# A change to a kernel

A Trainium2 kernel in raw Bass. Each change is traced through the code before it is run; then its result is given, and at the end why.

## The inputs

From the reference program:

~~~python
kernel_name = 'mk_gnn_resnorm_d2_gnn_r64_5e73b3'
~~~

The reference program's inputs, by name, type and shape:

~~~text
x: float32 [100000, 256]
src: int32 [25000]
dst: int32 [25000]
edge_attr_16: float32 [25000, 16]
edge_attr_4: float32 [25000, 4]
edge_weight: float32 [25000]
L1_gnn_W_up0: float32 [64, 64]
L1_gnn_W_up1: float32 [64, 64]
L1_gnn_M1: float32 [16, 64]
L1_gnn_M2: float32 [64, 64]
L1_gnn_M3: float32 [64, 64]
L1_gnn_M4: float32 [64, 256]
L1_gnn_W_lin0: float32 [64, 64]
L1_gnn_W_lin1: float32 [64, 64]
L1_gnn_Wsc0: float32 [64, 64]
L1_gnn_Wsc1: float32 [64, 64]
L1_gnn_Wc0: float32 [64, 5]
L1_gnn_Wc1: float32 [64, 4]
L1_gnn_WB0: float32 [64, 64]
L1_gnn_WB1: float32 [64, 64]
L1_gnn_gamma0: float32 [64]
L1_gnn_beta0: float32 [64]
L1_gnn_gamma1: float32 [64]
~~~

## The kernel

This version passes the check below. Parts that the changes do not touch are left out, as marked.

~~~python
from contextlib import ExitStack
import numpy as np
import concourse.bass as bass
import concourse.mybir as mybir
f32 = mybir.dt.float32
i32 = mybir.dt.int32
ALU = mybir.AluOpType
ACT = mybir.ActivationFunctionType
P = 128
D = 256
C = 64
TILES = 4
# ... lines 13 to 32 left out
def tensors(nc, ctx, shapes):
# ... lines 34 to 43 left out
    t.gram = sb("gram", [P, 1 + 2 * P])
# ... lines 45 to 50 left out
    t.hidden = sb("hidden", [P, n_pairs, P])
# ... lines 52 to 61 left out
    t.last = sb("last", [P, 2 * n_pairs])
    t.put = sb("put", [P, 2 * n_pairs], i32)
    return t
def prepare(nc, d, t):
    n_pairs = t.pairs
    COLS = 2 * n_pairs
    with ExitStack() as ctx:
# ... lines 69 to 115 left out
        with nc.Block() as block:
# ... lines 117 to 172 left out
            def _(act):
# ... lines 174 to 178 left out
                def silus(p, u):
                    for n, out in enumerate((hid1[:, u % 2, :], hid2[:, u % 2, :], t.hidden[:, p, :])):
# ... lines 181 to 476 left out
def node_stats(nc, d, t):
# ... lines 478 to 480 left out
    with ExitStack() as ctx:
# ... lines 482 to 503 left out
        with nc.Block() as block:
# ... lines 505 to 522 left out
            def _(pe):
# ... lines 524 to 532 left out
                def gram(c, u, start=False, stop=False):
# ... lines 534 to 541 left out
                for c in range(SLOTS):
                    products(c, c, 0, c >= 2)
                    if c >= 2:
                        gram(c - 2, c - 2, start=c == 2)
                with pe.Fori(1, n // SLOTS) as it:
                    for u in range(SLOTS):
                        products(it * SLOTS + u, u, it)
                        gram(it * SLOTS + u - 2, (u - 2) % SLOTS)
                gram(n - 2, (n - 2) % SLOTS)
                gram(n - 1, (n - 1) % SLOTS, stop=True)
# ... lines 552 to 565 left out
            def _(v):
# ... lines 567 to 570 left out
                    v.wait_ge(s_std, c + 1)
                    v.reciprocal(inv[:, u, :], std[:, u, :]).then_inc(s_r, 1)
                    v.wait_ge(s_r, c * 5 + 2)
                    v.tensor_tensor(near[:, u, :], inv[:, u, :], var[:, u, :], ALU.mult).then_inc(s_r, 1)
                    v.wait_ge(s_r, c * 5 + 3)
                    v.scalar_tensor_tensor(corr[:, u, :], near[:, u, :], -0.5, inv[:, u, :], ALU.mult, ALU.mult)\
                        .then_inc(s_r, 1)
                    v.wait_ge(s_r, c * 5 + 4)
                    v.scalar_tensor_tensor(t.rstd1[:, bass.ds(c * TILES, TILES)], corr[:, u, :], 1.5, inv[:, u, :],
                                           ALU.add, ALU.mult).then_inc(s_r, 1)
                    v.wait_ge(s_r, c * 5 + 5)
                    for i in range(TILES):
                        last = v.tensor_scalar(h[:, u, i, 1:1 + D], y[:, u % 2, i, :],
                                               t.rstd1[:, bass.ds(c * TILES + i, 1)], None, ALU.mult)
                    last.then_inc(s_h, 1)
                for c in range(SLOTS):
                    turn(c, c)
                with v.Fori(1, n // SLOTS) as it:
                    for u in range(SLOTS):
                        v.wait_ge(s_hout[u], it * 16)
                        v.wait_ge(s_gram, it * SLOTS + (u - SLOTS + 1))
                        turn(it * SLOTS + u, u)
                v.wait_ge(s_gram, n)
                v.tensor_copy(t.gram[:, 0:1 + P], gram_a[:, 0:1 + P])
                v.tensor_copy(t.gram[:, 1 + P:1 + 2 * P], gram_b[:, 0:P])
                v.drain()
def edges(nc, d, t):
    n = t.pairs
    with ExitStack() as ctx:
        def sb(name, shape, dt=f32):
            return ctx.enter_context(nc.sbuf_tensor(name, shape, dt))
        def ps(name, shape):
            return ctx.enter_context(nc.psum_tensor(name, shape, f32))
        def sem(name):
            return ctx.enter_context(nc.semaphore(name))
        hs = sb("hs", [P, 2, 2, D])
        hd = sb("hd", [P, 2, 2, 1 + D])
        marked = sb("marked", [P, 2, 1 + D])
        rowd = sb("rowd", [P, 2, 1 + PAIR], i32)
        at_s = sb("at_s", [P, 2, 2], i32)
        at_d = sb("at_d", [P, 2, 2], i32)
        hsT = sb("hsT", [P, 2, 2, P])
        hdT = sb("hdT", [P, 2, 2, P])
        lhid = sb("lhid", [P, 2, P])
        tpw = sb("tpw", [P, 2, 4, C])
        xs0 = sb("xs0", [P, 2, C])
        dx = sb("dx", [P, 2, 3, C])
        dot = sb("dot", [P, 2, C])
        ma = sb("ma", [P, 2, C])
        mb = sb("mb", [P, 2, C])
        pp = sb("pp", [P, 2, C])
        qq = sb("qq", [P, 2, C])
        mp = sb("mp", [P, 2, 3, C])
        mq = sb("mq", [P, 2, 3, C])
        msg = sb("msg", [P, 2, 2, 4, C])
        eq0 = sb("eq0", [P, 2, PAIR])
        own = sb("own", [P, 2, 2])
        eq1 = sb("eq1", [P, 2, P])
        ind = sb("ind", [P, 2, P])
        sumT = sb("sumT", [P, 2, 4, P])
        linT = sb("linT", [P, 4, P])
        sq = sb("sq", [P, 3, P])
        aff = sb("aff", [P, 2, P])
        vv = sb("vv", [P, P])
        pb = sb("pb", [P, P])
        pg = sb("pg", [P, P])
        basT = sb("basT", [P, 2, 4, P])
        o_sb = sb("o_sb", [P, 2, 2, D])
        sqo = sb("sqo", [P, 2, D])
        p_t = ps("p_t", [P, 2, 2, P])
        p_tpw = ps("p_tpw", [P, 2, 4, C])
        p_up = ps("p_up", [P, 2, 4, C])
        p_sum = ps("p_sum", [P, 4, P])
        p_lin = ps("p_lin", [P, 4, P])
        p_o = ps("p_o", [P, 2, D])
        p_carry = ps("p_carry", [P, 512])
        p_stat = ps("p_stat", [P, 512])
        s_hs = [sem(f"s_hs{i}") for i in range(2)]
        s_hd = [sem(f"s_hd{i}") for i in range(2)]
        s_row = [sem(f"s_row{i}") for i in range(2)]
# ... lines 651 to 660 stand in the diff
        def staged(eng, stages):
            lags = [lag for lag, _ in stages]
            low, high = min(lags), max(lags)
            first = high + 2 + (high % 2)
            end = (n - (-low if low < 0 else 0)) // 2 * 2
            def turn(p, u):
                for lag, stage in stages:
                    if not isinstance(p, int) or 0 <= p - lag < n:
                        stage(p - lag, (u - lag) % 2)
            for p in range(min(low, 0), first):
                turn(p, p % 2)
            with eng.Fori(first // 2, end // 2) as it:
                for u in range(2):
                    turn(it * 2 + u, u)
            for p in range(end, n + high):
                turn(p, p % 2)
        def before(p, k=1):
            return not isinstance(p, int) or p >= k
        def of_slot(p, u, per=16):
            return (p // 2 + 1) * per if isinstance(p, int) else (p - u) * (per // 2) + per
        with nc.Block() as block:
            @block.sync
            def _(sp):
                def rows_in(p, u):
                    if before(p, 2):
                        sp.wait_ge(q.eq, p - 1)
                        sp.wait_ge(q.ind, p - 1)
                    sp.dma_start(rowd[:, u, :], d.dst_row[bass.ds(p * PAIR, 1 + PAIR)].partition_broadcast(P))\
                        .then_inc(s_row[u], 16)
                def hd_out(p, u):
                    sp.wait_ge(s_hd[u], of_slot(p, u, 32))
                    sp.dma_start(d.hd[p], hd[:, u, :, 1:1 + D]).then_inc(s_hdout[u], 16)
                def o_out(p, u):
                    sp.wait_ge(q.osb, p + 1)
                    sp.dma_start(d.o[p], o_sb[:, u]).then_inc(s_oout[u], 16)
                staged(sp, [(0, rows_in), (3, hd_out), (5, o_out)])
                for u in range(2):
                    sp.wait_ge(s_oout[u], n // 2 * 16)
                    sp.wait_ge(s_hdout[u], n // 2 * 16)
            @block.gpsimd
            def _(pool):
                bound = pool.to_reg(t.chunks * CHUNK - 1)
                def senders(p, u):
                    if before(p, 2):
                        pool.wait_ge(q.ths, p - 1)
                    pool.tensor_copy(at_s[:, u, :], t.edge_idx[:, 0, bass.ds(p * 2, 2)]).then_inc(q.ats, 1)
                    pool.wait_ge(q.ats, p + 1)
                    pool.sem_inc(q.go, 1)
                    for j in range(2):
                        pool.indirect_dma_start(
                            hs[:, u, j, :], None, d.h, bass.IndirectOffsetOnAxis(ap=at_s[:, u, j:j + 1], axis=0),
# ... lines 712 to 720 stand in the diff
                    for j in range(2):
                        pool.indirect_dma_start(
                            hd[:, u, j, 1:1 + D], None, d.h, bass.IndirectOffsetOnAxis(ap=at_d[:, u, j:j + 1], axis=0),
                            bounds_check=bound, oob_is_err=False).then_inc(s_hd[u], 16)
                def masks(p, u):
                    if before(p, 2):
                        pool.wait_ge(q.psum, p - 1)
                    pool.tensor_copy(own[:, u, :], t.dstf[:, bass.ds(p * 2, 2)]).then_inc(q.own, 1)
                    pool.wait_ge(q.own, p + 1)
                    pool.wait_ge(s_row[u], of_slot(p, u))
                    pool.sem_inc(q.go, 1)
                    pool.tensor_scalar(eq0[:, u, :], rowd[:, u, 1:1 + PAIR], own[:, u, 0:1], None, ALU.is_equal)
                    pool.tensor_scalar(eq1[:, u, :], rowd[:, u, 1 + P:1 + PAIR], own[:, u, 1:2], None, ALU.is_equal)\
                        .then_inc(q.eq, 1)
                staged(pool, [(0, senders), (1, masks), (2, receivers)])
            @block.tensor
            def _(pe):
                def senders_T(p, u):
                    pe.wait_ge(s_hs[u], of_slot(p, u, 32))
                    if before(p, 4):
                        pe.wait_ge(q.hdT, p - 3)
                    for j in range(2):
                        for b in range(2):
                            last = nc.tensor.transpose(p_t[:, j, b, :], hs[:, u, j, b * P:(b + 1) * P], ident)
                    last.then_inc(q.ths, 1)
                def sums(p, u):
                    pe.wait_ge(q.msg, p + 1)
                    pe.wait_ge(q.eq, p + 1)
                    if before(p):
                        pe.wait_ge(q.sum, p)
                    for j in range(2):
                        own = eq0[:, u, 0:P] if j == 0 else eq1[:, u, :]
                        for x in range(4):
                            last = nc.tensor.matmul(p_sum[j * C:(j + 1) * C, x, :], msg[:, u, j, x, :], own,
                                                    start=True, stop=j == 0)
                            if j == 1:
                                last = nc.tensor.matmul(p_sum[C:2 * C, x, :], msg[:, u, 0, x, :],
                                                        eq0[:, u, P:PAIR], start=False, stop=True)
                    last.then_inc(q.psum, 1)
                def receivers_T(p, u):
                    pe.wait_ge(s_hd[u], of_slot(p, u, 32))
                    pe.wait_ge(q.hsT, p + 4 if not isinstance(p, int) else min(p + 4, n))
                    for j in range(2):
                        for b in range(2):
                            last = nc.tensor.transpose(p_t[:, j, b, :], hd[:, u, j, 1 + b * P:1 + (b + 1) * P], ident)
                    last.then_inc(q.thd, 1)
                def up(p, u):
                    pe.wait_ge(q.hsT, p + 1)
                    if before(p):
                        pe.wait_ge(q.m, p)
                    for j in range(2):
                        for b in range(2):
                            last = nc.tensor.matmul(p_up[:, j, 2 * b:2 * b + 2, :], hsT[:, j, b, :],
                                                    t.bd[:, UP + b, :], start=True, stop=True)
                    last.then_inc(q.up, 1)
                def weights(p, u):
                    pe.wait_ge(q.lhid, p + 1)
                    if before(p):
                        pe.wait_ge(q.tpw, p)
                    for j in range(2):
                        last = nc.tensor.matmul(p_tpw[:, j, :, :], lhid[:, j, :],
                                                t.m4[:, :], start=True, stop=True)
                    last.then_inc(q.ptpw, 1)
                def lin(p, u):
                    pe.wait_ge(q.sum, p + 1)
                    if before(p):
                        pe.wait_ge(q.lin, p)
                    nc.tensor.matmul(p_lin[:, 0, :], t.bd[:, LIN, :], sumT[:, u, 0, :], start=True, stop=True)
                    nc.tensor.matmul(p_lin[:, 1:4, :], t.bd[:, LIN + 1, :], sumT[:, u, 1:4, :],
                                     start=True, stop=True).then_inc(q.plin, 1)
                    nc.tensor.matmul(p_carry[:, 0:4], t.const[:, K_DUP:K_DUP + P], sumT[:, u, :, P - 1],
                                     start=True, stop=True).then_inc(q.carry, 1)
                def self_part(p, u):
                    pe.wait_ge(q.hdT, p + 1)
                    if before(p):
                        pe.wait_ge(q.osb, p)
                    for j in range(2):
                        for b in range(2):
                            last = nc.tensor.matmul(p_o[:, j, b * P:(b + 1) * P], hdT[:, j, b, :],
                                                    t.bd[:, SELF + b, :], start=j == 0 and b == 0, stop=False,
                                                    skip_group_check=True)
                    last.then_inc(q.self, 1)
                def basis_part(p, u):
                    pe.wait_ge(q.bas, p + 1)
                    for x in range(4):
                        last = nc.tensor.matmul(p_o[:, :, x * C:(x + 1) * C], basT[:, u, x, :],
                                                t.bd[:, WB + min(x, 1), :], start=False, stop=x == 3,
                                                skip_group_check=True)
                    last.then_inc(q.o, 1)
                def gram(p, u):
                    pe.wait_ge(q.marked, p + 1)
                    for j in range(2):
                        first = isinstance(p, int) and p == 0 and j == 0
                        for b in range(2):
# ... lines 815 to 822 stand in the diff
                        for at, of in ((0, sqo[:, j, 0:C]), (1, sqo[:, j, C:2 * C]), (1, sqo[:, j, 2 * C:3 * C]),
                                       (1, sqo[:, j, 3 * C:D]), (2, o_sb[:, u, j, 0:C])):
                            last = nc.tensor.matmul(p_stat[0:1, D + 1 + at * C:D + 1 + (at + 1) * C],
# ... lines 826 to 833 stand in the diff
                    if before(p):
                        act.wait_ge(q.ptpw, p)
                    for j in range(2):
                        half = slice(j * C, (j + 1) * C)
                        last = nc.scalar.activation(lhid[half, j:j + 1, :], t.hidden[half, bass.ds(p, 1), :], ACT.Copy)
                    last.then_inc(q.lhid, 1)
                def senders_out(p, u):
                    act.wait_ge(q.ths, p + 1)
                    if before(p):
                        act.wait_ge(q.up, p)
                    nc.scalar.activation(hsT[:, :, :, :], p_t[:, :, :, :], ACT.Copy).then_inc(q.hsT, 1)
                def weights_out(p, u):
                    act.wait_ge(q.ptpw, p + 1)
                    if before(p):
                        act.wait_ge(q.m, p)
                    nc.scalar.activation(tpw[:, :, :, :], p_tpw[:, :, :, :], ACT.Copy).then_inc(q.tpw, 1)
                def receivers_out(p, u):
                    act.wait_ge(q.thd, p + 1)
                    if before(p):
                        act.wait_ge(q.self, p)
                    nc.scalar.activation(hdT[:, :, :, :], p_t[:, :, :, :], ACT.Copy).then_inc(q.hdT, 1)
                def lin_out(p, u):
                    act.wait_ge(q.plin, p + 1)
                    if before(p):
                        act.wait_ge(q.bas, p)
                    nc.scalar.activation(linT[:, :, :], p_lin[:, :, :], ACT.Copy)
                    nc.scalar.activation(sq[:, :, :], p_lin[:, 1:4, :], ACT.Square)
                    for k in range(2):
                        last = nc.scalar.activation(aff[:, k, :], p_lin[:, 0, :], ACT.Identity,
                                                    scale=t.wc[:, k:k + 1], bias=t.wc[:, 2 + k:3 + k])
                    last.then_inc(q.lin, 1)
                def mark(p, u):
                    act.wait_ge(s_hd[u], of_slot(p, u, 32))
                    if before(p):
                        act.wait_ge(q.stat, p)
                    for j in range(2):
                        last = nc.scalar.activation(marked[:, j, :], hd[:, u, j, :], ACT.Copy,
                                                    scale=t.last[:, bass.ds(p * 2 + j, 1)])
                    last.then_inc(q.marked, 1)
                def out_out(p, u):
                    act.wait_ge(q.o, p + 1)
                    if before(p, 2):
                        act.wait_ge(s_oout[u], of_slot(p - 2, u))
                    if before(p):
                        act.wait_ge(q.stat, p)
                    nc.scalar.activation(o_sb[:, u, :, :], p_o[:, :, :], ACT.Copy).then_inc(q.osb, 1)
# ... lines 880 to 886 stand in the diff
                def continued(p, u):
                    v.wait_ge(s_row[u], of_slot(p, u))
                    for j in range(2):
                        half = slice(j * C, (j + 1) * C)
                        last = v.tensor_scalar(ind[half, u, :], rowd[half, u, 1 + j * P:1 + (j + 1) * P],
                                               rowd[half, u, 0:1], None, ALU.is_equal)
                    last.then_inc(q.ind, 1)
                def message(p, u):
                    sh = t.edge_sh[:, bass.ds(p * 2, 2), :]
                    sh0 = sh[:, :, 0:1].broadcast_to((P, 2, C))
                    shx = sh[:, :, 1:4].unsqueeze(3).broadcast_to((P, 2, 3, C))
                    k = 12 * p if isinstance(p, int) else p * 12
                    v.wait_ge(q.up, p + 1)
                    if before(p):
                        v.wait_ge(q.msg, p)
                    v.tensor_tensor(xs0[:, :, :], p_up[:, :, 0, :], sh0, ALU.mult)
                    v.tensor_tensor(dx[:, :, :, :], p_up[:, :, 1:4, :], shx, ALU.mult)
                    v.wait_ge(q.tpw, p + 1)
                    v.tensor_tensor(pp[:, :, :], p_up[:, :, 0, :], tpw[:, :, 1, :], ALU.mult)
                    v.tensor_tensor(qq[:, :, :], tpw[:, :, 2, :], sh0, ALU.mult)
                    v.drain()
                    v.tensor_tensor(dot[:, :, :], dx[:, :, 0, :], dx[:, :, 1, :], ALU.add)
                    v.tensor_tensor(ma[:, :, :], tpw[:, :, 0, :], xs0[:, :, :], ALU.mult)
                    v.tensor_tensor(mp[:, :, :, :], pp[:, :, :].unsqueeze(2).broadcast_to((P, 2, 3, C)), shx, ALU.mult)
                    v.tensor_tensor(mq[:, :, :, :], p_up[:, :, 1:4, :],
                                    qq[:, :, :].unsqueeze(2).broadcast_to((P, 2, 3, C)), ALU.mult)
                    v.drain()
                    v.tensor_tensor(dot[:, :, :], dot[:, :, :], dx[:, :, 2, :], ALU.add)
                    if before(p, 2):
                        v.wait_ge(q.psum, p - 1)
                    v.tensor_tensor(msg[:, u, :, 1:4, :], mp[:, :, :, :], mq[:, :, :, :], ALU.add)
                    v.drain()
                    v.tensor_tensor(mb[:, :, :], tpw[:, :, 3, :], dot[:, :, :], ALU.mult).then_inc(q.m, 1)
                    v.drain()
                    v.tensor_tensor(msg[:, u, :, 0, :], ma[:, :, :], mb[:, :, :], ALU.add).then_inc(q.msg, 1)
                def carried(p, u):
                    v.wait_ge(q.psum, p + 1)
                    if before(p):
                        v.wait_ge(q.carry, p)
                        for x in range(4):
                            last = v.scalar_tensor_tensor(sumT[:, u, x, :], ind[:, u, :], p_carry[:, x:x + 1],
                                                          p_sum[:, x, :], ALU.mult, ALU.add)
                    else:
                        last = v.tensor_copy(sumT[:, u, :, :], p_sum[:, :, :])
                    last.then_inc(q.sum, 1)
                def basis(p, u):
                    A0, c4, w3, c0, w0, c2 = linT[:, 0, :], *(t.wc[:, k:k + 1] for k in (4, 5, 6, 7, 8))
                    v.wait_ge(q.lin, p + 1)
                    v.tensor_tensor(vv[:, :], sq[:, 0, :], sq[:, 1, :], ALU.add)
                    v.tensor_tensor(pb[:, :], aff[:, 0, :], A0, ALU.mult)
                    v.tensor_tensor(pg[:, :], aff[:, 1, :], A0, ALU.mult)
                    v.drain()
                    v.tensor_tensor(vv[:, :], vv[:, :], sq[:, 2, :], ALU.add)
                    v.drain()
                    v.scalar_tensor_tensor(pb[:, :], vv[:, :], c4, pb[:, :], ALU.mult, ALU.add)
                    v.scalar_tensor_tensor(pg[:, :], vv[:, :], w3, pg[:, :], ALU.mult, ALU.add)
                    v.drain()
                    v.scalar_tensor_tensor(pb[:, :], pb[:, :], c0, A0, ALU.add, ALU.mult)
                    if before(p, 2):
                        v.wait_ge(q.o, p - 1)
                    v.scalar_tensor_tensor(basT[:, u, 1:4, :], pg[:, :].unsqueeze(1).broadcast_to((P, 3, P)), w0,
                                           linT[:, 1:4, :], ALU.add, ALU.mult)
                    v.drain()
                    v.scalar_tensor_tensor(basT[:, u, 0, :], vv[:, :], c2, pb[:, :], ALU.mult, ALU.add)\
                        .then_inc(q.bas, 1)
                    v.drain()
                v.memset(hd[:, :, :, 0:1], 1.0)
                v.memset(lhid[:, :, :], 0.0).then_inc(q.clear, 1)
                staged(v, [(1, continued), (1, message), (2, carried), (3, basis)])
                v.wait_ge(q.stat, n)
                v.tensor_tensor(t.gram[:, 0:1], t.gram[:, 0:1], p_stat[:, D:D + 1], ALU.subtract)
                v.tensor_tensor(t.gram[:, 1:1 + D], t.gram[:, 1:1 + D], p_stat[:, 0:D], ALU.subtract)
                v.tensor_copy(t.edge_sums[:, :], p_stat[0:1, D + 1:D + 1 + 3 * C])
                v.drain()
def norms(nc, t):
    nodes = float(t.nodes)
    with ExitStack() as ctx:
        def sb(name, shape, dt=f32):
            return ctx.enter_context(nc.sbuf_tensor(name, shape, dt))
        gm = sb("gm", [P, 2, P])
# ... lines 967 to 982 left out
        with nc.Block() as block:
            @block.vector
            def _(v):
                v.memset(gm[:, :, :], 0.0)
                v.drain()
                for b in range(2):
                    for j in range(2):
                        part = slice(j * C, (j + 1) * C)
                        at = 1 + b * P + j * C
                        last = v.tensor_copy(gm[part, b, part], t.gram[part, at:at + C])
                last = v.tensor_scalar(va[:, 2, :], t.wstk[:, 0, :], t.gram[:, 0:1], None, ALU.mult)
# ... lines 994 to 1047 left out
            def _(pe):
# ... lines 1049 to 1054 left out
                nc.tensor.matmul(rows[:, 0:3 * C], t.const[0:1, K_ONES:K_ONES + P], t.edge_sums[:, :],
                                 start=True, stop=False, skip_group_check=True)
                nc.tensor.matmul(rows[:, 0:C], low, va[:, 0, :], start=False, stop=False, skip_group_check=True)
                nc.tensor.matmul(rows[:, C:2 * C], high, va[:, 0, :], start=False, stop=False, skip_group_check=True)
                nc.tensor.matmul(rows[:, C:2 * C], ones, va[:, 1, :], start=False, stop=False, skip_group_check=True)
                nc.tensor.matmul(rows[:, 2 * C:3 * C], low, va[:, 2, :], start=False, stop=True,
                                 skip_group_check=True).then_inc(s_rows, 1)
# ... lines 1062 to 1185 left out
def receiver_outputs(nc, d, t):
    n = t.pairs
    with ExitStack() as ctx:
# ... lines 1189 to 1192 left out
        hd = sb("hd2", [P, 2, 2, D])
# ... lines 1194 to 1207 left out
        with nc.Block() as block:
            @block.sync
            def _(sp):
                def load(p, u):
                    sp.dma_start(hd[:, u], d.hd[p]).then_inc(s_in[u], 16)
# ... lines 1213 to 1246 left out
            def _(v):
                def turn(p, u, warm=True, it=None):
# ... lines 1249 to 1251 left out
                    v.tensor_tensor(z[:, u], z[:, u], hd[:, u], ALU.add).then_inc(s_z, 1)
# ... lines 1253 to 1355 left out
def declare(nc, arrays, shapes):
    def given(name):
        a = arrays[name]
        return nc.dram_tensor(f"in_{name}", a.shape, mybir.dt.from_np(a.dtype), kind="ExternalInput").ap()
# ... lines 1360 to 1367 left out
    d.hd = nc.dram_tensor("hd_scratch", (shapes["pairs"], P, 2, D), f32, kind="Internal").ap()
# ... lines 1369 to 1382 left out
~~~

## The check

Each version is built for the chip and then run in the instruction-level simulator with its race detector on. The run must end, and the outputs must be finite and agree with the reference within bounds. A version can fail by a data race, a semaphore race, a deadlock, NaN or inf, wrong values, a read of memory that it has not written, or a refusal by the build. The simulator fills memory that was never written with NaN and refuses most reads of bytes that still belong to an earlier tile.

## Change 1, to the kernel above

~~~diff
--- before.py
+++ after.py
@@ -651,10 +651,10 @@
         s_oout = [sem(f"s_oout{i}") for i in range(2)]
         s_hdout = [sem(f"s_hdout{i}") for i in range(2)]
         q = Named()
-        (q.ths, q.hsT, q.thd, q.hdT, q.lhid, q.ptpw, q.tpw, q.up, q.m, q.msg, q.eq, q.own, q.ind, q.psum, q.carry, q.sum,
+        (q.ths, q.hsT, q.thd, q.hdT, q.lhid, q.ptpw, q.tpw, q.up, q.m, q.msg, q.gram, q.eq, q.own, q.ind, q.psum, q.carry, q.sum,
          q.plin, q.lin, q.bas, q.self, q.marked, q.o, q.osb, q.sq, q.stat, q.ats, q.atd, q.clear, q.go) = map(
             sem, ("s_ths", "s_hsT", "s_thd", "s_hdT", "s_lhid", "s_ptpw", "s_tpw", "s_up", "s_m", "s_msg",
-                  "s_eq", "s_own", "s_ind", "s_psum", "s_carry", "s_sum", "s_plin", "s_lin", "s_bas", "s_self", "s_marked", "s_o",
+                  "s_gram_recv", "s_eq", "s_own", "s_ind", "s_psum", "s_carry", "s_sum", "s_plin", "s_lin", "s_bas", "s_self", "s_marked", "s_o",
                   "s_osb", "s_sq", "s_stat", "s_ats", "s_atd", "s_clear", "s_go"))
         ident = t.const[:, K_IDENT:K_IDENT + P]
         UP, SELF, LIN, WB = 0, 2, 4, 6
@@ -712,9 +712,8 @@
                             bounds_check=bound, oob_is_err=False).then_inc(s_hs[u], 16)
                 def receivers(p, u):
                     if before(p, 2):
-                        pool.wait_ge(q.thd, p - 1)
                         pool.wait_ge(s_hdout[u], of_slot(p - 2, u))
-                        pool.wait_ge(q.self, p - 1)
+                        pool.wait_ge(q.gram, p - 1)
                     pool.tensor_copy(at_d[:, u, :], t.edge_idx[:, 1, bass.ds(p * 2, 2)]).then_inc(q.atd, 1)
                     pool.wait_ge(q.atd, p + 1)
                     pool.sem_inc(q.go, 1)
@@ -815,8 +814,9 @@
                             of = hd[:, u, j, 1 + b * P:1 + (b + 1) * P]
                             nc.tensor.matmul(p_stat[:, b * P:(b + 1) * P], of, marked[:, j, 1 + b * P:1 + (b + 1) * P],
                                              start=first and b == 0, stop=False, skip_group_check=True)
-                        nc.tensor.matmul(p_stat[:, D:D + 1], hd[:, u, j, 1:1 + P], marked[:, j, 0:1],
-                                         start=False, stop=False, skip_group_check=True)
+                        last = nc.tensor.matmul(p_stat[:, D:D + 1], hd[:, u, j, 1:1 + P], marked[:, j, 0:1],
+                                                start=False, stop=False, skip_group_check=True)
+                    last.then_inc(q.gram, 1)
                 def stat(p, u):
                     pe.wait_ge(q.sq, p + 1)
                     for j in range(2):
@@ -826,8 +826,8 @@
                                                     marked[:, j, 0:1], of, start=False, stop=False,
                                                     skip_group_check=True)
                     last.then_inc(q.stat, 1)
-                staged(pe, [(3, lin), (5, stat), (4, gram), (4, self_part), (1, up), (1, weights), (0, senders_T), (2, sums),
-                            (3, receivers_T), (4, basis_part)])
+                staged(pe, [(1, up), (1, weights), (5, stat), (4, self_part), (0, senders_T), (2, sums), (3, lin),
+                            (4, gram), (3, receivers_T), (4, basis_part)])
             @block.scalar
             def _(act):
                 def hidden(p, u):
@@ -880,7 +880,7 @@
                     act.wait_ge(q.osb, p + 1)
                     nc.scalar.activation(sqo[:, :, :], o_sb[:, u, :, :], ACT.Square).then_inc(q.sq, 1)
                 act.wait_ge(q.clear, 1)
-                staged(act, [(3, lin_out), (4, mark), (1, weights_out), (0, hidden), (0, senders_out),
+                staged(act, [(1, weights_out), (0, hidden), (4, mark), (0, senders_out), (3, lin_out),
                              (3, receivers_out), (4, out_out)])
             @block.vector
             def _(v):
~~~

### Trace

**Step 1. The diff in order.**
- Names: adds `q.gram` after `q.msg` and `"s_gram_recv"` after `"s_msg"`.
- Pool `receivers`: the waits `q.thd >= p - 1` and `q.self >= p - 1` go, and `q.gram >= p - 1` comes. They guard the `hd[u]` and `at_d[u]` slots and `s_hd[u]`.
- PE `gram`: the column matmul into `p_stat[:, D:D + 1]` is kept as `last`, and `last.then_inc(q.gram, 1)` follows the `j` loop.
- PE stage order: `up, weights, stat, self_part, senders_T, sums, lin, gram, receivers_T, basis_part`, with lags unchanged.
- ACT stage order: `weights_out, hidden, mark, senders_out, lin_out, receivers_out, out_out`, with lags unchanged.

**Step 2. Names.** Targets run `..., q.m, q.msg, q.gram, q.eq` and strings run `..., "s_m", "s_msg", "s_gram_recv", "s_eq"`. The insertion is at the same position, so counts and pairs agree. `q.gram` lives on `q`, `t.gram` on `t`, and the local function `gram` is a third name. One more semaphore makes 30 in this tuple plus 10 in the lists, below the 256 on the core, of which some are reserved.

**Step 3. The count of `q.gram`.** `last` is rebound for j = 0 and j = 1, and one increment follows the loop, so each pair adds 1. `receivers(2)` waits for 1, meaning gram(0); `receivers(p)` waits for p − 1, meaning gram(p − 2). That is the pair that last held slot u. Only PE increments it.

**Step 4. Are all readers of `hd[u]` still covered?** The readers of pair p − 2 are `receivers_T`, `mark`, `gram` and the `hd_out` DMA.
- `hd_out`: `pool.wait_ge(s_hdout[u], of_slot(p - 2, u))` remains. For p = 2 it asks for 16, the completed DMA of pair 0.
- `gram`: its last matmul carries the increment.
- `mark`: gram(p − 2) begins with `pe.wait_ge(q.marked, p + 1)` for its own p, so both activations precede it.
- `receivers_T`: this lost its explicit wait. receivers_T(p − 2) runs at turn p + 1 (lag 3), gram(p − 2) at turn p + 2 (lag 4). The Trainium skill's page "TensorE: Matmul & The Clock Gate" states that MATMULs start and complete in program order and that a PE transpose is a MATMUL in transpose mode. The gram increment therefore covers the transposes' reads.
`self_part` reads `hdT`, not `hd`, so its wait protected these bytes only by following gram in the old list. The new order moves `self_part` ahead of `gram`; keeping `q.self` alone would have been short, but `q.gram` replaces it.

**Step 5. `at_d` and the `s_hd` count.** `at_d[u]` is rewritten while an earlier indirect DMA could read its offsets. That DMA's completion was awaited by `hd_out(p - 2)` through `s_hd[u]`, and `s_hdout` follows. Could a later increment of `s_hd[u]` meet an older wait? Waiters for pair p − 2 are `hd_out`, `receivers_T` and `mark`; all three lie behind the two waits of step 4. No.

**Step 6. Does any cycle close?** Take a general turn T on every queue.
- PE `up(T-1)`: needs hsT T (ACT turn T − 1) and m T − 1 (message(T − 2), DVE turn T − 1).
- PE `weights(T-1)`: lhid T and tpw T − 1, both ACT turn T − 1.
- PE `stat(T-5)`: sq T − 4, ACT turn T − 1.
- PE `self_part(T-4)`: hdT T − 3 and osb T − 4, ACT turn T − 1.
- PE `senders_T(T)`: Pool senders at turn T, first in Pool's list, and hdT T − 3.
- PE `sums(T-2)`: msg, eq and sum, all turn T − 1.
- PE `lin(T-3)`: sum T − 2 (carried, DVE turn T − 1) and lin T − 3 (ACT turn T − 1).
- PE `gram(T-4)`: marked T − 3, ACT turn T. ACT first runs `weights_out(T-1)` (PE second item), `hidden(T)` (same) and `mark(T-4)`, which needs stat T − 4 (PE third item). All precede gram on PE.
- PE `receivers_T(T-3)`: hsT T + 1, ACT `senders_out(T)`, fed by PE's fifth item.
- ACT `lin_out(T-3)`: PE's seventh item and bas T − 3 (DVE turn T − 1). `receivers_out` and `out_out` follow PE's last items.
- Pool `receivers(T-2)`: gram(T − 4) at PE turn T, and hd_out(T − 4) at SP turn T − 1.
PE in turn T needs from Pool only `senders(T)`, which stands before `receivers`; the rest comes from turn T − 1. DVE `carried(T-2)` needs psum T − 1 and carry T − 2, both PE turn T, while PE's turn T needs no DVE work of turn T. No cycle.

**Step 7. Ends.** At turn 4, Pool's receivers(2) waits for gram(0). gram(0) needs mark(0), which skips the stat wait by `if before(p)`, and receivers(0) ran at Pool turn 2. The PE loop starts at p = 8, since high is 5. At the tail, turn n + 3 runs mark(n − 1) and gram(n − 1), and turn n + 4 runs stat(n − 1). Here `min(p + 4, n)` keeps the hsT target reachable.

**Step 8. `lin` now after `sums`.** `sums(T-2)` overwrites `p_sum` only after sum T − 2, when carried(T − 3) has read it. `lin(T-3)` reads `sumT` slot (T − 3) % 2. The next writer of that slot, carried(T − 1), waits carry T − 1, which is lin(T − 2). `p_carry` is overwritten by lin(T − 2) only after sum T − 1, so after carried(T − 2) read it.

**Step 9. `p_stat`, `marked` and `p_o`.** The opening flag is on gram(0), j = 0, b = 0, at turn 4; stat(0) comes at turn 5, so the one bank clear still precedes every accumulation. `marked` is single: mark(T − 4) waits stat T − 4, whose matmul follows gram(T − 5) on PE. `p_o` sees self_part(T − 4) before basis_part(T − 4) in one turn, and the next self_part waits osb. `p_stat` is read by DVE only after `q.stat >= n`, and gram(n − 1) stands before that.

**Step 10. `p_t`, `hsT`, `hdT` and `lhid`.** senders_T(T) waits hdT T − 3, so receivers_out(T − 4) has read `p_t`. receivers_T(T − 3) waits hsT T + 1, so senders_out(T) has. `hdT` is rewritten after self T − 3, `hsT` after up T, and `lhid` after ptpw T. None of these waits was removed. Each of the eight PSUM tensors fills 2 KiB, so different tensors do not share a bank.

**Step 11. Weighing.** No access is left unordered, no increment is lost, and no cycle appears. The riskiest access is the indirect DMA into `hd[:, u, j, 1:1 + D]` without `q.thd`; `pool.wait_ge(q.gram, p - 1)` closes it through PE's order. The forecast is a pass.

Verdict before the run: it passes the check (chance of passing: 93 in 100).

### Result

The version passed the check.

## Why change 1 passed

A near version failed with a data race:

~~~text
RaceCondition: Single-core race (core 0)
WRITE(hd) without proper synchronization with prior op READ(hd) which is Activation instruction #1300, but this WRITE is only synchronized with Activation instructions through #1296. The current op is SDMA packets on SWDGE queue 0 (qPoolDynamic) engines 0,1,2,3,4,5,6,7,8,9,10,11,12,13,14,15 (#212 on engine 0).
Prior Instruction I-2543 : ACT Activation wait:S[s_hd0]>=32 out=[dt.float32@marked_set:[[514, 128], [1, 257]]] in=[dt.float32@hd_set:[[1028, 128], [1, 257]], 0, dt.float32@last_set:[[196, 128], [1, 1]], 0] func=ActivationFunctionType.Copy 
[cut]
~~~

From that version to this one:

~~~diff
--- before.py
+++ after.py
@@ -652,8 +652,8 @@
         s_hdout = [sem(f"s_hdout{i}") for i in range(2)]
         q = Named()
-        (q.ths, q.hsT, q.thd, q.hdT, q.lhid, q.ptpw, q.tpw, q.up, q.m, q.msg, q.eq, q.own, q.ind, q.psum, q.carry, q.sum,
+        (q.ths, q.hsT, q.thd, q.hdT, q.lhid, q.ptpw, q.tpw, q.up, q.m, q.msg, q.gram, q.eq, q.own, q.ind, q.psum, q.carry, q.sum,
          q.plin, q.lin, q.bas, q.self, q.marked, q.o, q.osb, q.sq, q.stat, q.ats, q.atd, q.clear, q.go) = map(
             sem, ("s_ths", "s_hsT", "s_thd", "s_hdT", "s_lhid", "s_ptpw", "s_tpw", "s_up", "s_m", "s_msg",
-                  "s_eq", "s_own", "s_ind", "s_psum", "s_carry", "s_sum", "s_plin", "s_lin", "s_bas", "s_self", "s_marked", "s_o",
+                  "s_gram_recv", "s_eq", "s_own", "s_ind", "s_psum", "s_carry", "s_sum", "s_plin", "s_lin", "s_bas", "s_self", "s_marked", "s_o",
                   "s_osb", "s_sq", "s_stat", "s_ats", "s_atd", "s_clear", "s_go"))
         ident = t.const[:, K_IDENT:K_IDENT + P]
@@ -713,7 +713,6 @@
                 def receivers(p, u):
                     if before(p, 2):
-                        pool.wait_ge(q.thd, p - 1)
                         pool.wait_ge(s_hdout[u], of_slot(p - 2, u))
-                        pool.wait_ge(q.self, p - 1)
+                        pool.wait_ge(q.gram, p - 1)
                     pool.tensor_copy(at_d[:, u, :], t.edge_idx[:, 1, bass.ds(p * 2, 2)]).then_inc(q.atd, 1)
                     pool.wait_ge(q.atd, p + 1)
@@ -816,6 +815,7 @@
                             nc.tensor.matmul(p_stat[:, b * P:(b + 1) * P], of, marked[:, j, 1 + b * P:1 + (b + 1) * P],
                                              start=first and b == 0, stop=False, skip_group_check=True)
-                        nc.tensor.matmul(p_stat[:, D:D + 1], hd[:, u, j, 1:1 + P], marked[:, j, 0:1],
-                                         start=False, stop=False, skip_group_check=True)
+                        last = nc.tensor.matmul(p_stat[:, D:D + 1], hd[:, u, j, 1:1 + P], marked[:, j, 0:1],
+                                                start=False, stop=False, skip_group_check=True)
+                    last.then_inc(q.gram, 1)
                 def stat(p, u):
                     pe.wait_ge(q.sq, p + 1)
~~~

The riskiest edit drops `q.self` and `q.thd` before the indirect DMA refills `hd[:, u, j, 1:1 + D]`. Four things read that slot for pair p − 2. The store is awaited through `s_hdout[u]`. The other three lie behind `pool.wait_ge(q.gram, p - 1)`: gram(p − 2) begins with `pe.wait_ge(q.marked, p + 1)`, so both mark activations are done; its own matmuls read `hd`; and receivers_T(p − 2) stands one turn earlier on PE, where the Trainium skill's TensorE page has matmuls completing in program order.

In the old list `gram` stood before `self_part`, so `q.self` carried mark's completion along. The near version's difference does not touch the stage lists, so it already had `self_part` ahead of `gram` while still waiting on `q.self`. self_part(p − 2) waits only for `q.hdT` and `q.osb`, which reach back to the ACT turn before mark(p − 2). The message names the ACT read of `hd_set` into `marked_set`, #1300, covered only through #1296. Counting the new ACT order fits: `S[s_hd0]>=32` makes #1300 the first activation of mark(0), in turn 4. No out_out has run by then, so turn 3 ends with receivers_out(0), which is #1296 and is what `q.hdT` reports to self_part(0). One weights_out and two hidden follow, then mark at #1300. The rule is from the code: a semaphore raised by a matmul, as `q.self` and `q.gram` are here, covers only what that matmul waited for or follows on PE.

The trace in hindsight. The forecast was right. Step 4 decided it: it listed the readers of `hd[u]`, tied each to a wait, and said "keeping `q.self` alone would have been short", which is the near version's fault. The recounts hold: 30 names in the tuple and 10 in the lists, first PE loop turn at 8, receivers(2) waiting for gram(0). The result settles, for the simulator, the cycle search of step 6 and the reordered `lin`, `stat` and `gram` of steps 8 and 9. A run on a chip is not run. No step rested on left-out lines.

To carry over. When stages of one engine are reordered, check each wait elsewhere that covered a buffer's readers only because its incrementing stage followed another stage; here `q.self` ceased to cover mark once `self_part` preceded `gram`.
